# A change to a kernel

A Trainium2 kernel in raw Bass. Each change is traced through the code before it is run; then its result is given, and at the end why.

## The inputs

From the reference program:

~~~python
kernel_name = 'mk_metaformer_d4_conv_nhwc128_r4_2532b5'
~~~

The reference program's inputs, by name, type and shape:

~~~text
x: float32 [1, 128, 128, 32]
L0_conv_ln_in_w: float32 [32]
L0_conv_ln_in_b: float32 [32]
L0_conv_Wga: float32 [32, 32]
L0_conv_bga: float32 [32]
L0_conv_Wla: float32 [32, 32]
L0_conv_bla: float32 [32]
L0_conv_Wgb: float32 [32, 32]
L0_conv_bgb: float32 [32]
L0_conv_Wlb: float32 [32, 32]
L0_conv_blb: float32 [32]
L0_conv_ln_o_w: float32 [32]
L0_conv_ln_o_b: float32 [32]
L0_conv_Wgo: float32 [32, 32]
L0_conv_bgo: float32 [32]
L0_conv_Wlo: float32 [32, 32]
L0_conv_blo: float32 [32]
L0_ffn_gate_w: float32 [16, 32]
L0_ffn_gate_b: float32 [16]
L0_ffn_weight1: float32 [16, 33, 128]
L0_ffn_weight2: float32 [16, 129, 32]
L1_conv_mask: float32 [1, 128, 128]
L1_conv_w_ap: float32 [32, 32]
L1_conv_b_ap: float32 [32]
L1_conv_w_ag: float32 [32, 32]
L1_conv_b_ag: float32 [32]
L1_conv_w_bp: float32 [32, 32]
L1_conv_b_bp: float32 [32]
L1_conv_w_bg: float32 [32, 32]
L1_conv_b_bg: float32 [32]
L1_conv_w_g: float32 [32, 32]
L1_conv_b_g: float32 [32]
L1_conv_w_z: float32 [32, 32]
L1_conv_b_z: float32 [32]
L1_conv_ln_in_w: float32 [32]
L1_conv_ln_in_b: float32 [32]
L1_conv_ln_out_w: float32 [32]
L1_conv_ln_out_b: float32 [32]
L1_ffn_W: float32 [32, 32]
L1_ffn_V: float32 [32, 32]
L1_ffn_gamma: float32 [32]
L1_ffn_beta: float32 [32]
L2_conv_W: float32 [9, 32, 32]
L2_ffn_W: float32 [32, 32]
L2_ffn_V: float32 [32, 32]
L2_ffn_gamma: float32 [32]
L2_ffn_beta: float32 [32]
L3_conv_norm_g: float32 [32]
L3_conv_norm_b: float32 [32]
L3_conv_w1: float32 [32, 64]
L3_conv_b1: float32 [64]
L3_conv_w2: float32 [32, 64]
L3_conv_b2: float32 [64]
L3_conv_wg: float32 [32, 32]
L3_conv_bg: float32 [32]
L3_conv_onorm_g: float32 [32]
L3_conv_onorm_b: float32 [32]
L3_conv_wo: float32 [32, 32]
L3_conv_bo: float32 [32]
L3_ffn_router_w: float32 [32, 8]
L3_ffn_router_b: float32 [8]
L3_ffn_expert_w: float32 [8, 32, 32]
L3_ffn_expert_b: float32 [8, 32]
~~~

## The kernel

This version passes the check below. Parts that the changes do not touch are left out, as marked.

~~~python
from contextlib import ExitStack
import concourse.bass as bass
from concourse import mybir
from concourse.alu_op_type import AluOpType as ALU
F32 = mybir.dt.float32
I32 = mybir.dt.int32
BF16 = mybir.dt.bfloat16
ACT = mybir.ActivationFunctionType
AX = mybir.AxisListType
N = 128
C = 32
G, S = 4, 32
NC = N * C
GC = G * C
BANK = 512
Q = 8
LAG = 2
LOADS = 4
SQ = S // Q
E0, K0, H0 = 16, 8, 128
SEG = N // E0
SEGI = N // SEG
SEGT = SEGI * N
E3 = 8
TAPS = 9
CHUNK = 16
WARM = 12
ROUNDS = ((CHUNK - WARM, WARM, 0), (0, CHUNK, WARM))
STEPS = WARM + CHUNK
STREAMS = 2
NCH = NC // CHUNK
NS = NCH // STREAMS
NCH_N = N // CHUNK
NS_N = NCH_N // STREAMS
STREAM_ORDER = ((0, 1), (1, 0))
ROWCH = N // CHUNK
ROWS_S = ROWCH // STREAMS
GENERAL_ROUNDS = G * NCH - 1
GENERAL_SCANS = ROWCH - 1
EPS, EPS_C = 1e-5, 1e-6
TRIS = ("L0", "L1", "L3")
POOL_CONSTS = 11
DVE_CONSTS = 11
PAR_FIRST = 16 * 2
PAR_LOADS = 16 * 4
SCAN_COPIES = 36
FAR = 1.0e30
FIXED_TOL = 2.0 ** -22
PAR = {}
# ... lines 50 to 59 left out
NPAR = _at
ROW = {}
# ... lines 62 to 66 left out
NROW = _at
class Stage:
    def __init__(self, name, src, dst, scratch, eps, e2):
        self.name, self.s, self.at = name, {}, {}
        self.src, self.dst, self.scratch = src, dst, scratch
        self.eps, self.e2 = eps, e2
        self.ready = None
        self.function = None
        self.banks_free = []
        self.wbank = self.wcol = 0
def build(nc, x_d, par_d, row_d, mask_d, w1_d, w2_d, w2l_d, out_d):
    with ExitStack() as ctx:
        def sb(name, shape, dt=F32):
            return ctx.enter_context(nc.sbuf_tensor(name, shape, dt))
        def sem(name):
            return ctx.enter_context(nc.semaphore(name))
        XR = sb("x_rows", [N, NC])
        XC = sb("x_cols", [N, NC])
        Z = sb("z", [N, NC])
        SQR = sb("squares", [N, NC])
        ZT = sb("z_t", [GC, S, N])
        AB = sb("ab", [N, 2 * NC])
        AT = ZT
        GATE = sb("gate", [N, NC])
        SIG = sb("sig", [N, 2, 2 * GC])
        TMP = sb("tmp", [N, 2, 2 * BANK])
# ... lines 93 to 95 left out
        stats = sb("stats", [N, 4, N])
        ident = sb("ident", [N, N])
        d32 = sb("d32", [N, C])
        d16 = sb("d16", [N, E0])
        e16 = sb("e16", [E0, SEG, E0])
        m4 = sb("m4", [N, G])
        m8 = sb("m8", [N, SEG])
        cent = sb("cent", [GC, GC])
        same32 = sb("same32", [N, G, C])
        same16 = sb("same16", [N, SEG, E0])
        shift = sb("shift", [N, N])
        eps = sb("eps", [N, 4])
        onesf = sb("onesf", [1, N])
# ... lines 109 to 118 left out
        PSUM = ctx.enter_context(nc.psum_tensor("psum", [N, 8 * BANK], F32))
        def bank(b, cols=BANK, n=1):
            return PSUM[:, b * BANK:b * BANK + (n - 1) * BANK + cols]
        def blocks(t):
            return t[:, 0:NC].rearrange("p (g s c) -> p g s c", g=G, s=S)
        def pcol(name, rows=GC):
            a, n = PAR[name]
            return par[0:rows, a:a + n]
        def prow(name):
            a, n = ROW[name]
            return row[0:1, a:a + n]
# ... lines 130 to 135 left out
        const_dve = sem("const_dve")
        const_act = sem("const_act")
        X_LOADED = [[(x_in[q * LOADS // Q], 16)] for q in range(Q)]
# ... lines 139 to 150 left out
        def stage(name, kinds, own="", src=None, dst=None, scratch=None, eps=0, e2=0.0):
            L = Stage(name, src, dst, scratch, eps, e2)
            for kind in kinds.split():
                if kind not in shared:
                    shared[kind] = [0, {}]
                    for word in families[kind].split():
                        shared[kind][1][word.split(":")[0]] = sem(f"{kind}_{word.split(':')[0]}")
                before, sems = shared[kind]
                shared[kind][0] += 1
                for word in families[kind].split():
                    key, n = word.split(":")
                    L.s[key], L.at[key] = sems[key], before * int(n)
            for key in own.split():
                L.s[key], L.at[key] = sem(f"{name}_{key}"), 0
            return L
        def wait_all(eng, levels):
            for s, v in levels:
                eng.wait_ge(s, v)
        t0 = stage("L0", "norm weights ones tri", "at_ps at_act at_dve", src=XR, scratch=XC, eps=0, e2=EPS)
        v0 = stage("V0", "turn_x", src=XR, dst=XC)
# ... lines 171 to 174 left out
        v1 = stage("V1", "turn_x", src=XC, dst=XR)
        sc = stage("SC", "norm turn", "pads w_dve w_pool conv row0 row1 kept chk chk_ps flag g_conv g_row0 g_row1 g_turned"
                   " y_ps done", src=XR, eps=2, e2=0.0)
        v2 = stage("V2", "turn_x", src=XR, dst=XC)
        r2 = stage("R2", "norm turn rec", "g_ps g_y0 g_y1 g_edge_ps g_edge g_turned", src=XC, eps=1, e2=0.0)
        t3 = stage("L3", "norm weights ones tri", src=XC, scratch=XR, eps=0, e2=EPS)
        f3 = stage("F3", "norm ones turn", "w_dve w_pe rank hot rt_ps top diff sg e_ps e_mul e_half e_sum done", src=XC, eps=1, e2=0.0)
        x_done = lambda L: [(L.s["done"], L.at["done"] + S // 4)]
        x_chunks = lambda L: [[(L.s["done"], L.at["done"] + q + 1)] for q in range(Q)]
        turned = lambda L: [(L.s["act"], L.at["act"] + 4), (L.s["dve"], L.at["dve"] + 4)]
        t0.ready = X_LOADED
        v0.ready = x_done(t0)
        f0.ready = [turned(v0)] * Q
# ... lines 188 to 193 left out
        t3.ready = x_chunks(r2)
        f3.ready = x_chunks(t3)
        for L in (t0, t1, t3, f3):
            L.function = ACT.Sigmoid
        f0.function = ACT.Exp
        r1.banks_free = [(t1.s["o_mul"], t1.at["o_mul"] + S // 4)]
        t3.banks_free = x_done(r2)
        f3.early_banks_free = [(t3.s["o_mul"], t3.at["o_mul"] + S // 4 - 1)]
        f3.banks_free = [(t3.s["o_mul"], t3.at["o_mul"] + S // 4)]
        def ln_parts():
            return [stats[:, k, :].rearrange("p (q s g) -> p q s g", q=Q, g=G) for k in range(4)]
        def over_c(t):
            return t.unsqueeze(3).to_broadcast([N, SQ, G, C])
        def by_block(t):
            return t[:, 0:NC].rearrange("p (s g c) -> p s g c", g=G, s=S)
        LN_STEPS = Q + LAG + 2
        def ln_dve_step(dve, L, u):
            X4 = by_block(L.src) if L is sc else blocks(L.src).rearrange("p g s c -> p s g c")
            Z4, SQ4 = by_block(Z), by_block(SQR)
            SUM, MEAN, SS, RSTD = ln_parts()
            q, before, first = u, u - LAG, u - LAG - 1
            if 0 <= q < Q:
                wait_all(dve, L.ready[q])
                r = slice(SQ * q, SQ * (q + 1))
                dve.tensor_reduce(SUM[:, q], X4[:, r], AX.X, ALU.add).then_inc(L.s["sum"], 1)
            if 0 <= before < Q:
                dve.wait_ge(L.s["square"], L.at["square"] + before + 1)
# ... lines 221 to 225 left out
            if 0 <= first < Q:
                dve.wait_ge(L.s["std"], L.at["std"] + first + 1)
                dve.reciprocal(RSTD[:, first], SUM[:, first]).then_inc(L.s["rstd"], 1)
            if 0 <= q < Q:
                dve.wait_ge(L.s["mean"], L.at["mean"] + q + 1)
                dve.tensor_tensor(Z4[:, r], X4[:, r], over_c(MEAN[:, q]), ALU.subtract).then_inc(L.s["centred"], 1)
        def ln_act_step(act, L, u):
            Z4, SQ4 = by_block(Z), by_block(SQR)
            SUM, _, SS, _ = ln_parts()
            q = u - LAG
            if 0 <= q < Q:
                act.wait_ge(L.s["sumsq"], L.at["sumsq"] + q + 1)
                act.activation(SUM[:, q], SS[:, q], ACT.Sqrt, bias=eps[:, L.eps:L.eps + 1],
                               scale=(1.0 + L.e2) / C).then_inc(L.s["std"], 1)
                if q == Q - 1 and L.function is not None:
                    warm_table(act, L.function)
# ... lines 242 to 255 left out
        def ln_pool_step(pool, L, u):
            q = u - LAG - 1
            if 0 <= q < Q:
                Z4, r = by_block(Z), slice(SQ * q, SQ * (q + 1))
                pool.wait_ge(L.s["square"], L.at["square"] + q + 1)
                last_c = C
                if "one" in L.s:
                    last_c = C - 1
                    pool.memset(Z4[:, r, :, last_c:], 1.0).then_inc(L.s["one"], 1)
                pool.wait_ge(L.s["rstd"], L.at["rstd"] + q + 1)
                rstd = ln_parts()[3][:, q].unsqueeze(3).to_broadcast([N, SQ, G, last_c])
                pool.tensor_tensor(Z4[:, r, :, 0:last_c], Z4[:, r, :, 0:last_c], rstd, ALU.mult).then_inc(L.s["z"], 1)
        def ln_dve(dve, L):
            for u in range(LN_STEPS):
                ln_dve_step(dve, L, u)
        def ln_act(act, L):
            warm_table(act, ACT.Sqrt)
            act.wait_ge(const_pool, POOL_CONSTS)
            for u in range(LN_STEPS):
                ln_act_step(act, L, u)
        def ln_pool(pool, L):
            for u in range(LN_STEPS):
                ln_pool_step(pool, L, u)
        warmed = [0]
        def warm_table(act, function):
            k = warmed[0]
            warmed[0] += 1
            if k == 0:
                act.wait_ge(const_pool, POOL_CONSTS)
            act.activation(warm_out[:, k:k + 1], onesf[0:1, 0:1], function)
        def turn_pe(pe, L, b, src, ps="zt_ps", act="zt_act", dve="zt_dve"):
            if b >= 2:
                pe.wait_ge(L.s[dve if b % 2 else act], L.at[dve if b % 2 else act] + b // 2)
            for k in range(4):
                m = pe.transpose(bank(b % 2)[:, k * N:(k + 1) * N], src(4 * b + k), ident[:, :])
            m.then_inc(L.s[ps], 1)
        def turn_copy(eng, L, b, dst, done, ps="zt_ps"):
            eng.wait_ge(L.s[ps], L.at[ps] + b + 1)
            if b % 2:
                eng.tensor_copy(dst, bank(b % 2)).then_inc(L.s[done], 1)
            else:
                eng.activation(dst, bank(b % 2), ACT.Copy).then_inc(L.s[done], 1)
        def block_of(t):
            return lambda s: t[:, s * GC:(s + 1) * GC]
        def turn_z_pe(pe, L, b):
            pe.wait_ge(L.s["z"], L.at["z"] + b + 1)
            if "one" in L.s:
                pe.wait_ge(L.s["one"], L.at["one"] + b + 1)
            if b >= 2:
                pe.wait_ge(L.s["zt"], L.at["zt"] + b - 1)
            for k in range(4):
                m = pe.transpose(bank(b % 2)[:, k * N:(k + 1) * N], block_of(Z)(4 * b + k), ident[:, :])
            m.then_inc(L.s["zt_ps"], 1)
        def turn_all_z_pe(pe, L):
            for b in range(S // 4):
                turn_z_pe(pe, L, b)
        def consts_pool(pool):
            pool.memset(ident[:, :], 0.0).then_inc(const_pool, 1)
            pool.wait_ge(const_pool, 1)
            pool.affine_select(out=ident[:, :], in_=ident[:, :], compare_op=ALU.not_equal, fill=1.0, base=0,
# ... lines 316 to 320 left out
            for k, v in enumerate((EPS_C * EPS, EPS, EPS_C)):
                pool.memset(eps[:, k:k + 1], v).then_inc(const_pool, 1)
            pool.memset(onesf[:, :], 1.0).then_inc(const_pool, 1)
            pool.memset(last[:, :, 0:C - 1], 0.0).then_inc(const_pool, 1)
            pool.memset(last[:, :, C - 1:], 1.0).then_inc(const_pool, 1)
            pool.memset(gw[:, :, :], 0.0).then_inc(const_pool, 1)
        def consts_dve(dve):
            dve.wait_ge(const_pool, POOL_CONSTS)
            i3 = ident[:, :]
            dve.tensor_reduce(d32[:, :], i3.rearrange("p (g c) -> p c g", g=G), AX.X, ALU.add).then_inc(const_dve, 1)
            dve.tensor_reduce(m4[:, :], i3.rearrange("p (g c) -> p g c", g=G), AX.X, ALU.add).then_inc(const_dve, 1)
            dve.tensor_reduce(d16[:, :], i3.rearrange("p (s e) -> p e s", e=E0), AX.X, ALU.add).then_inc(const_dve, 1)
            dve.tensor_reduce(m8[:, :], i3.rearrange("p (s e) -> p s e", e=E0), AX.X, ALU.add).then_inc(const_dve, 1)
            dve.wait_ge(const_dve, 4)
            g_c = [N, G, C]
            dve.tensor_scalar(cent[:, :].rearrange("p (g c) -> p g c", g=G), m4[:, :].unsqueeze(2).to_broadcast(g_c),
                              -1.0 / C, None, ALU.mult).then_inc(const_dve, 1)
            dve.wait_ge(const_dve, 5)
            dve.tensor_tensor(cent[:, :], cent[:, :], ident[:, :], ALU.add).then_inc(const_dve, 1)
            dve.tensor_scalar(same32[:, :, :], d32[:, :].unsqueeze(1).to_broadcast(g_c), 1.0 / G, None, ALU.mult)\
                .then_inc(const_dve, 1)
            dve.tensor_copy(same16[:, :, :], d16[:, :].unsqueeze(1).to_broadcast([N, SEG, E0])).then_inc(const_dve, 1)
            dve.tensor_copy(e16[:, :, :], d16[0:E0, :].unsqueeze(1).to_broadcast([E0, SEG, E0])).then_inc(const_dve, 1)
            dve.tensor_scalar(fold[:, :].rearrange("p (g c) -> p g c", g=G), m4[:, :].unsqueeze(2).to_broadcast(g_c),
                              d32[:, C - 1:C], -1.0, ALU.mult, ALU.mult).then_inc(const_dve, 1)
            dve.wait_ge(const_dve, 10)
            dve.tensor_tensor(fold[:, :], fold[:, :], ident[:, :], ALU.add).then_inc(const_dve, 1)
        def fold_biases(pe, out, w, b, lnb_at=None, w0=None):
            pe.matmul(out, fold[:, :], w, start=True, stop=False)
            if lnb_at is not None:
                pe.matmul(out, lnb_at, w0, start=False, stop=False)
            return pe.matmul(out, last[0:1, :, :], b, start=False, stop=True)
        def by_groups(w, k):
            shape = [GC, k, G, C]
            return w.rearrange("p (k c) -> p k c", k=k).unsqueeze(2).to_broadcast(shape), \
                m4[:, :].unsqueeze(1).unsqueeze(3).to_broadcast(shape)
        TRI_W = 4
        def tri_weights1_dve(dve, L):
            l, sm = L.name, L.s["w_half"]
            dve.tensor_scalar(scaled[l][:, :], pcol(f"{l}_w"), pcol(f"{l}_lnw"), None, ALU.mult).then_inc(sm, 1)
            dve.tensor_scalar(wotmp[l][:, GC:], pcol(f"{l}_wo"), pcol(f"{l}_low"), None, ALU.mult).then_inc(sm, 1)
            dve.tensor_scalar(lnb_at[l][:, :], last[:, :, :].rearrange("p g c -> p (g c)"), pcol(f"{l}_lnb", C), None,
                              ALU.mult).then_inc(sm, 1)
            dve.wait_ge(sm, L.at["w_half"] + 2)
            dve.tensor_tensor(wotmp[l][:, 0:GC].rearrange("p (g c) -> p g c", g=G),
                              wotmp[l][:, GC:].unsqueeze(1).to_broadcast([GC, G, C]),
                              m4[:, :].unsqueeze(2).to_broadcast([GC, G, C]), ALU.mult).then_inc(sm, 1)
        def tri_weights2_dve(dve, L):
            l, sm = L.name, L.s["w_dve"]
            dve.wait_ge(L.s["w_pe"], L.at["w_pe"] + 1)
            w, m = by_groups(bank(L.wbank)[:, 0:5 * C], 5)
            dve.tensor_tensor(wp[l][:, :, :].rearrange("p k (g c) -> p k g c", g=G), w, m, ALU.mult).then_inc(sm, 1)
            dve.tensor_copy(bo[l][:, :], bank(L.wbank)[:, 160:192]).then_inc(sm, 1)
            dve.tensor_copy(wo[l][:, 0, :], bank(L.wbank)[:, 192:320]).then_inc(sm, 1)
            dve.tensor_copy(wo[l][:, 1, :], cent[:, :]).then_inc(sm, 1)
        def tri_weights_pe(pe, L):
            l = L.name
            pe.wait_ge(const_dve, DVE_CONSTS)
            pe.wait_ge(L.s["w_half"], L.at["w_half"] + TRI_W)
            pe.matmul(bank(L.wbank)[:, 160:192], pcol(f"{l}_lob", C).to_broadcast([C, N]), pcol(f"{l}_wo", C),
                      start=True, stop=False)
            pe.matmul(bank(L.wbank)[:, 160:192], onesf[:, :], prow(f"{l}_bo"), start=False, stop=True)
            pe.matmul(bank(L.wbank)[:, 192:320], cent[:, :], wotmp[l][:, 0:GC], start=True, stop=True)
            fold_biases(pe, bank(L.wbank)[:, 0:5 * C], scaled[l][:, :], prow(f"{l}_b"), lnb_at[l][:, :], pcol(f"{l}_w", C))\
                .then_inc(L.s["w_pe"], 1)
        LIN = BANK // 2
        TRI_LN = 5
        KB = [2, 3, 4, 5]
        GB = [6, 7]
        def tri_pe(pe, L):
# ... lines 391 to 405 left out
            for b in range(S // 4):
                turn_z_pe(pe, L, b)
                if b == ahead:
                    pe.wait_ge(L.s["w_dve"], L.at["w_dve"] + TRI_W)
                    wait_all(pe, L.banks_free)
                if ahead <= b < ahead + 4:
# ... lines 412 to 431 left out
            def out_project(b):
                pe.wait_ge(L.s["kt"], L.at["kt"] + b + 1)
                if b >= 3:
                    pe.wait_ge(L.s["o_mul"], L.at["o_mul"] + b - 2)
                for k in range(4):
                    m = pe.matmul(PSUM[:, (2 + 2 * (b % 3)) * BANK + k * 2 * GC:(2 + 2 * (b % 3)) * BANK + (k + 1) * 2 * GC],
                                  ZT[:, 4 * b + k, :], wo[l][:, :, :], start=True, stop=True)
                m.then_inc(L.s["o_ps"], 1)
# ... lines 440 to 450 left out
        def o_bank(b):
            o = (2 + 2 * (b % 3)) * BANK
            return PSUM[:, o:o + 2 * BANK].rearrange("p (s w f) -> p s w f", s=4, w=2)
        def k_copy(eng, L, b):
            eng.wait_ge(L.s["k_ps"], L.at["k_ps"] + b + 1)
            out = Z[:, :].rearrange("p (s g c) -> p c g s", g=G, c=C)[:, 4 * b:4 * b + 4]
            src = bank(KB[b % 4]).rearrange("p (c g s) -> p c g s", c=4, g=G)
            if b % 2:
                eng.tensor_copy(out, src).then_inc(L.s["k_dve"], 1)
            else:
                eng.activation(out, src, ACT.Copy).then_inc(L.s["k_act"], 1)
# ... lines 462 to 477 left out
            def out_square(b):
                act.wait_ge(L.s["o_ps"], L.at["o_ps"] + b + 1)
                act.activation(SQR[:, b * BANK:(b + 1) * BANK].rearrange("p (s f) -> p s f", s=4),
                               o_bank(b)[:, :, 1, :], ACT.Square).then_inc(L.s["o_sq"], 1)
            def out_deviation(b):
                act.wait_ge(L.s["o_sum"], L.at["o_sum"] + b + 1)
                act.activation(stats[:, 0, 16 * b:16 * b + 16], stats[:, 2, 16 * b:16 * b + 16], ACT.Sqrt,
                               bias=eps[:, 1:2], scale=1.0 / C).then_inc(L.s["o_std"], 1)
# ... lines 486 to 495 left out
        def tri_dve(dve, L, after, between={}):
            to_ab = AB[:, :].rearrange("p (a c g s) -> p a g s c", a=2, c=C, g=G)
            def gate_bias(b):
                cols = slice(b * BANK, (b + 1) * BANK)
                dve.wait_ge(L.s["gate"], L.at["gate"] + b + 1)
                dve.tensor_tensor(L.scratch[:, cols].rearrange("p (n c) -> p n c", c=C),
                                  GATE[:, cols].rearrange("p (n c) -> p n c", c=C),
                                  bo[L.name][:, :].unsqueeze(1).to_broadcast([N, 16, C]), ALU.mult)\
                    .then_inc(L.s["xg"], 1)
# ... lines 505 to 525 left out
            def out_sum(b):
                dve.wait_ge(L.s["o_sq"], L.at["o_sq"] + b + 1)
                dve.tensor_reduce(stats[:, 2, 16 * b:16 * b + 16],
                                  SQR[:, b * BANK:(b + 1) * BANK].rearrange("p (n c) -> p n c", c=C), AX.X, ALU.add)\
                    .then_inc(L.s["o_sum"], 1)
            def out_inverse(b):
                dve.wait_ge(L.s["o_std"], L.at["o_std"] + b + 1)
                dve.reciprocal(stats[:, 3, 16 * b:16 * b + 16], stats[:, 0, 16 * b:16 * b + 16]).then_inc(L.s["o_rstd"], 1)
            def out_gate(b):
                dve.wait_ge(L.s["o_rg"], L.at["o_rg"] + b + 1)
                if b >= 2:
                    dve.wait_ge(L.s["done"], L.at["done"] + b - 1)
                dve.tensor_tensor(TMP[:, b % 2, 0:BANK].rearrange("p (s f) -> p s f", s=4), o_bank(b)[:, :, 0, :],
                                  GATE[:, b * BANK:(b + 1) * BANK].rearrange("p (s f) -> p s f", s=4), ALU.mult)\
                    .then_inc(L.s["o_mul"], 1)
# ... lines 541 to 549 left out
        def tri_pool(pool, L, after):
            X4 = blocks(L.src)
            XB = L.scratch
            def add_x(b):
                x = XB[:, b * BANK:(b + 1) * BANK].rearrange("p (s g c) -> p s g c", s=4, g=G)
                pool.wait_ge(L.s["xg"], L.at["xg"] + b + 1)
                pool.tensor_tensor(x, x, X4[:, :, 4 * b:4 * b + 4, :].rearrange("p g s c -> p s g c"), ALU.add)\
                    .then_inc(L.s["xb"], 1)
# ... lines 558 to 589 left out
        def turn_x_pe(pe, V):
            src = V.src[:, :].rearrange("p (n c) -> p c n", c=C)
            wait_all(pe, V.ready)
            for b in range(C // 4):
                if b >= 4:
                    pe.wait_ge(V.s["dve" if b % 2 else "act"], V.at["dve" if b % 2 else "act"] + b // 2 - 1)
                for k in range(4):
                    m = pe.transpose(bank(b % 4)[:, k * N:(k + 1) * N], src[:, 4 * b + k, :], ident[:, :])
                m.then_inc(V.s["ps"], 1)
        def turn_x_copy(eng, V, odd):
            dst = V.dst[:, :].rearrange("p (n c) -> p c n", c=C)
            for b in range(odd, C // 4, 2):
                eng.wait_ge(V.s["ps"], V.at["ps"] + b + 1)
                src = bank(b % 4).rearrange("p (c n) -> p c n", c=4)
                if odd:
                    eng.tensor_copy(dst[:, 4 * b:4 * b + 4, :], src).then_inc(V.s["dve"], 1)
                else:
                    eng.activation(dst[:, 4 * b:4 * b + 4, :], src, ACT.Copy).then_inc(V.s["act"], 1)
        LOG = AB[:, 0:SEGT + K0]
        REPL = AB[:, SEGT + K0:2 * (SEGT + K0)]
        PROB = SQR[:, 0:SEGT]
        WGT = SQR[:, SEGT:2 * SEGT]
        WT = GATE[:, 0:SEGI * N].rearrange("p (i f) -> p i f", i=SEGI)
        PM = TMP[:, 0, 0:SEG * C].rearrange("p (s c) -> p s c", s=SEG)
        best = sb("best", [N, 4 * K0])
        top = sb("top", [N, 6, K0])
# ... lines 616 to 624 left out
        def f0_weights_dve(dve):
            v = gw[:, :, :].rearrange("p q (b r e) -> p q b r e", b=G, r=2)
            for q in range(2):
                dve.tensor_tensor(v[:, q, :, q, :], pcol("gate").unsqueeze(1).to_broadcast([GC, G, E0]),
                                  m4[:, :].unsqueeze(2).to_broadcast([GC, G, E0]), ALU.mult).then_inc(f0.s["w_dve"], 1)
        def f0_pe(pe):
            L = f0
# ... lines 632 to 652 left out
            def pool_rows(b):
                name = "wt_dve" if b % 2 else "wt_act"
                pe.wait_ge(L.s[name], L.at[name] + b // 2 + 1)
                for i in range(4 * b, 4 * b + 4):
                    m = pe.matmul(bank(7)[:, 128:128 + SEG * C], WT[:, i, :], zi[:, i], start=(i == 0), stop=(i == SEGI - 1))
                return m
# ... lines 659 to 698 left out
        def f0_act(act):
            L = f0
# ... lines 701 to 716 left out
        def f0_pool(pool):
            pool.memset(LOG[:, SEGT:], -FAR).then_inc(f0.s["pad"], 1)
            pool.wait_ge(f0.s["pad"], 1)
            pool.memset(hid[C:C + 1, 0, :], 1.0).then_inc(f0.s["pad"], 1)
            pool.wait_ge(f0.s["pad"], 2)
        def f0_dve(dve):
            L = f0
# ... lines 724 to 801 left out
        Y = AB[:, 0:(N + 1) * S].rearrange("p (n s) -> p n s", s=S)
# ... lines 803 to 812 left out
        for L in (r1, r2):
            rec_w[L.name] = {k: sb(f"{L.name}_{k}", [GC, GC]) for k in ("wbd", "wraw", "vt")}
            rec_w[L.name] |= {"wbn": wbn, "wbnt": wbnt}
        def rec_weights1_dve(dve, L):
            W = rec_w[L.name]
            for name, key in (("W", "wbd"), ("VT", "vt")):
                dve.tensor_tensor(W[key][:, :].rearrange("p (g c) -> p g c", g=G),
                                  pcol(f"{L.name}_{name}").unsqueeze(1).to_broadcast([GC, G, C]),
                                  m4[:, :].unsqueeze(2).to_broadcast([GC, G, C]), ALU.mult).then_inc(L.s["w_half"], 1)
        def rec_weights2_dve(dve, L):
            dve.wait_ge(L.s["w_pe"], L.at["w_pe"] + 1)
            dve.tensor_copy(rec_w[L.name]["wraw"][:, :], bank(L.wbank)[:, L.wcol:L.wcol + GC]).then_inc(L.s["w_dve"], 1)
        def rec_weights_pe(pe, L):
            pe.wait_ge(L.s["w_half"], L.at["w_half"] + 2)
            pe.transpose(bank(L.wbank)[:, L.wcol:L.wcol + GC], rec_w[L.name]["wbd"][:, :], ident[:, :])\
                .then_inc(L.s["w_pe"], 1)
        ZTIME = ZT[:, :, :].rearrange("p s f -> p (s f)").rearrange("p (n s) -> p n s", s=S)
        def chunks(t, off, h):
            return t[:, bass.ds(off + h * NS_N * CHUNK, NS_N, CHUNK), :]
        def rec_step(pe, L, off, k, h):
            W, o = rec_w[L.name], bank(2 * h + k, NS)
            return (pe.matmul(o, W["wbnt"][:, :], chunks(ZTIME, off, h), start=True, stop=False),
                    lambda: pe.matmul(o, W["vt"][:, :], chunks(Y, off, h), start=False, stop=True))
        def rec_pe(pe, L):
            W = rec_w[L.name]
            def turn_y(b):
                for s in range(4 * b, 4 * b + 4):
                    m = pe.transpose(bank(4 + b % 4)[:, s % 4 * N:(s % 4 + 1) * N], Y[:, 1:, s], ident[:, :])
                return m
# ... lines 842 to 932 left out
        def rec_pool(pool, L):
            pool.wait_ge(L.s["z"], L.at["z"] + Q)
            for h in range(STREAMS):
                pool.memset(chunks(Y, CHUNK - WARM, h), 0.0).then_inc(L.s[f"step_y{h}"], 1)
        def set_flag(dve, L, differences):
            dve.wait_ge(L.s["chk_ps"], L.at["chk_ps"] + 1)
            dve.tensor_reduce(flag_f[:, :], differences, AX.X, ALU.max).then_inc(L.s["flag"], 1)
            dve.wait_ge(L.s["flag"], L.at["flag"] + 1)
            dve.tensor_scalar(flag_i[:, :], flag_f[:, :], FIXED_TOL, None, ALU.is_gt).then_inc(L.s["flag"], 1)
        def rec_dve(dve, L, after):
            W = rec_w[L.name]
# ... lines 944 to 1002 left out
        NB = N // G
        ROWB = NB + 2
        RIN = GATE[:, :].rearrange("p (i n) -> p i n", i=N)
        SCN = AB[:, 0:(N + 1) * ROWB].rearrange("p (i n) -> p i n", n=ROWB)
# ... lines 1007 to 1024 left out
        def scan_rows(t, off, h):
            return t[:, bass.ds(off + h * ROWS_S * CHUNK, ROWS_S, CHUNK), :]
        def scan_pool(pool):
            L = sc
            pool.wait_ge(L.s["z"], L.at["z"] + Q)
            pool.memset(SCN[:, 0, :], 0.0).then_inc(L.s["pads"], 1)
            pool.memset(SCN[:, 1:, 0:ROWB:ROWB - 1], 0.0).then_inc(L.s["pads"], 1)
            pool.wait_ge(L.s["zt"], L.at["zt"] + NB // 4)
            for h in range(STREAMS):
                pool.tensor_copy(scan_rows(SCN[:, :, 1:1 + NB], CHUNK - WARM, h), scan_rows(RIN, CHUNK - WARM - 1, h))\
                    .then_inc(L.s[f"row{h}"], 1)
        def scan_pe(pe):
            L = sc
# ... lines 1038 to 1040 left out
            def turn_rows(b):
                for n in range(4 * b, 4 * b + 4):
                    m = pe.transpose(bank(4 + b % 4)[:, n % 4 * N:(n % 4 + 1) * N], SCN[:, 1:, 1 + n], ident[:, :])
                return m
            def step(off, h):
                for b in range(3):
                    m = pe.matmul(bank(2 + h, ROWS_S * NB), toep[:, b, :, :], scan_rows(SCN[:, :, b:b + NB], off, h),
                                  start=(b == 0), stop=(b == 2))
                return m
# ... lines 1050 to 1062 left out
            pe.wait_ge(L.s["chk"], L.at["chk"] + 2)
            pe.transpose(bank(1)[0:1, 0:GC], mv[:, 10:11], ident[:, :]).then_inc(L.s["chk_ps"], 1)
            turn_rows(2).then_inc(L.s["y_ps"], 1)
            turn_rows(3).then_inc(L.s["y_ps"], 1)
# ... lines 1067 to 1082 left out
            for b in range(4, NB // 4):
                pe.wait_ge(L.s["done"], L.at["done"] + b - 3)
                turn_rows(b).then_inc(L.s["y_ps"], 1)
        def scan_dve(dve):
            L = sc
            dve.wait_ge(L.s["zt"], L.at["zt"] + NB // 4)
            def row_step(off, h):
                return dve.scalar_tensor_tensor(
                    out=scan_rows(SCN[:, :, 1:1 + NB], off + 1, h),
                    in0=bank(2 + h, ROWS_S * NB).rearrange("p (k n) -> p k n", n=NB), scalar=0.0,
                    in1=scan_rows(RIN, off, h), op0=ALU.max, op1=ALU.add)
            for h in range(STREAMS):
                dve.wait_ge(L.s[f"row{h}"], L.at[f"row{h}"] + 1)
            for r, (first, steps, before) in enumerate(ROUNDS):
# ... lines 1097 to 1101 left out
                for k in range(steps):
                    for h in range(STREAMS):
                        dve.wait_ge(L.s["conv"], L.at["conv"] + 2 * (before + k) + h + 1)
                        row_step(first + k, h).then_inc(L.s[f"row{h}"], 1)
            dve.wait_ge(L.s["row0"], L.at["row0"] + STEPS + 1)
            dve.wait_ge(L.s["row1"], L.at["row1"] + STEPS + 1)
            dve.tensor_tensor(differ.rearrange("p (k n) -> p k n", n=NB), kept, ends, ALU.subtract)\
                .then_inc(L.s["chk"], 1)
            dve.wait_ge(L.s["chk"], L.at["chk"] + 1)
            dve.tensor_reduce(mv[:, 10:11], differ, AX.X, ALU.max, apply_absolute_value=True).then_inc(L.s["chk"], 1)
            set_flag(dve, L, bank(1)[0:1, 0:GC])
            for h in range(STREAMS):
# ... lines 1114 to 1123 left out
                dve.wait_ge(L.s["g_turned"], L.at["g_turned"] + 1)
            for b in range(NB // 4):
                dve.wait_ge(L.s["y_ps"], L.at["y_ps"] + b + 1)
                x = XR[:, b * BANK:(b + 1) * BANK]
                dve.tensor_tensor(x, x, bank(4 + b % 4), ALU.add).then_inc(L.s["done"], 1)
        wr = sb("wr", [GC, G, E3])
        we = sb("we", [GC, E3, G, C])
        rank = sb("rank", [N, E3], BF16)
        NE = N * E3
        RT = [AB[:, k * NE:(k + 1) * NE].rearrange("p (n e) -> p n e", e=E3) for k in range(8)]
        M1, M2, DIF, W1S, W2S = (SQR[:, k * N:(k + 1) * N] for k in range(5))
        ranks16 = sb("ranks16", [N, 2, N, E3], BF16)
        rmax16 = sb("rmax16", [N, 2, N], BF16)
        RANK1, RANK2, R1M, R2M = ranks16[:, 0], ranks16[:, 1], rmax16[:, 0], rmax16[:, 1]
        HALF = Z[:, 0:2 * BANK].rearrange("p (h f) -> p h f", h=2)
        F3_LOGITS_READ = 6
        LOGITS = bank(2, n=2).rearrange("p (n e) -> p n e", e=E3)
        def f3_bank(s):
            return 2 + 2 * ((s + 1) % 3)
        F3_COLS = E3 + E3 * C
        def f3_weights_pool(pool):
            for e in range(E3):
                pool.memset(rank[:, e:e + 1], float(E3 - e)).then_inc(f3.s["rank"], 1)
        def f3_weights_dve(dve):
            L = f3
            dve.wait_ge(L.s["w_pe"], L.at["w_pe"] + 1)
            src = bank(L.wbank)
            dve.tensor_tensor(wr[:, :, :], src[:, 0:E3].unsqueeze(1).to_broadcast([GC, G, E3]),
                              m4[:, :].unsqueeze(2).to_broadcast([GC, G, E3]), ALU.mult).then_inc(L.s["w_dve"], 1)
            w, m = by_groups(src[:, E3:F3_COLS], E3)
            dve.tensor_tensor(we[:, :, :, :], w, m, ALU.mult).then_inc(L.s["w_dve"], 1)
        def f3_weights_pe(pe):
            a, b = PAR["router"][0], ROW["router_b"][0]
            fold_biases(pe, bank(f3.wbank)[:, 0:F3_COLS], par[:, a:a + F3_COLS], row[0:1, b:b + F3_COLS])\
                .then_inc(f3.s["w_pe"], 1)
        def f3_pe(pe):
            L = f3
            pe.wait_ge(L.s["w_dve"], L.at["w_dve"] + 2)
            def route(b):
                pe.wait_ge(L.s["zt"], L.at["zt"] + b + 1)
                for s in range(4 * b, 4 * b + 4):
                    m = pe.matmul(bank(2 + s // 16)[:, s % 16 * G * E3:(s % 16 + 1) * G * E3], ZT[:, s, :], wr[:, :, :],
                                  start=True, stop=True)
                return m
            for b in range(S // 4):
                turn_z_pe(pe, L, b)
                if b == 5:
                    wait_all(pe, L.early_banks_free)
                    for a in range(b - 1):
                        route(a)
                if b >= 5:
                    route(b - 1)
            wait_all(pe, L.banks_free)
            route(7).then_inc(L.s["rt_ps"], 1)
            for s in range(S):
                if s == 2:
                    pe.wait_ge(L.s["top"], L.at["top"] + F3_LOGITS_READ)
                if s >= 3:
                    pe.wait_ge(L.s["e_mul"], L.at["e_mul"] + s - 2)
                for h in range(2):
                    o = bank(f3_bank(s) + h)
                    e = slice(4 * h, 4 * h + 4)
                    m = pe.matmul(o, ZT[:, s, :], we[:, e, :, :], start=True, stop=True)
                m.then_inc(L.s["e_ps"], 1)
        def f3_act(act):
            L = f3
            act.wait_ge(L.s["diff"], L.at["diff"] + 1)
            act.activation(W1S, DIF, ACT.Sigmoid).then_inc(L.s["sg"], 1)
            act.activation(W2S, DIF, ACT.Sigmoid, scale=-1.0).then_inc(L.s["sg"], 1)
        def f3_dve(dve):
            L = f3
            n = [0]
            sm = L.s["top"]
            def then(ins):
                n[0] += 1
                ins.then_inc(sm, 1)
                dve.wait_ge(sm, n[0])
            def per_e(t):
                return t.unsqueeze(2).to_broadcast([N, N, E3])
            ranks = rank[:, :].unsqueeze(1).to_broadcast([N, N, E3])
            dve.wait_ge(L.s["rank"], L.at["rank"] + E3)
            dve.wait_ge(L.s["rt_ps"], L.at["rt_ps"] + 1)
            def choose(logits, m, rm, hot, r, second=False):
                then(dve.tensor_reduce(m, logits, AX.X, ALU.max))
                if second:
                    dve.tensor_tensor(DIF, M1, M2, ALU.subtract).then_inc(L.s["diff"], 1)
                then(dve.tensor_tensor(r, logits, per_e(m), ALU.is_equal))
                then(dve.tensor_tensor(r, r, ranks, ALU.mult))
                then(dve.tensor_reduce(rm, r, AX.X, ALU.max))
                then(dve.tensor_tensor(hot, r, per_e(rm), ALU.is_equal))
            choose(LOGITS, M1, R1M, RT[1], RANK1)
            then(dve.scalar_tensor_tensor(out=RT[2], in0=RT[1], scalar=-FAR, in1=LOGITS, op0=ALU.mult, op1=ALU.add))
            choose(RT[2], M2, R2M, RT[3], RANK2, second=True)
            dve.wait_ge(L.s["sg"], L.at["sg"] + 2)
            then(dve.tensor_tensor(RT[3], RT[3], per_e(W2S), ALU.mult))
            dve.wait_ge(L.s["hot"], L.at["hot"] + 1)
            then(dve.tensor_tensor(RT[4], RT[5], RT[3], ALU.add))
            wts = RT[4].rearrange("p (s g) e -> p s e g", g=G)
            def weigh(s):
                dve.wait_ge(L.s["e_ps"], L.at["e_ps"] + s + 1)
                if s >= 2:
                    dve.wait_ge(L.s["e_half"], L.at["e_half"] + s - 1)
                o = f3_bank(s) * BANK
                dve.tensor_tensor(TMP[:, s % 2, :].rearrange("p (e g c) -> p e g c", e=E3, g=G),
                                  PSUM[:, o:o + 2 * BANK].rearrange("p (e g c) -> p e g c", e=E3, g=G),
                                  wts[:, s].unsqueeze(3).to_broadcast([N, E3, G, C]), ALU.mult).then_inc(L.s["e_mul"], 1)
            def total(s):
                dve.wait_ge(L.s["e_half"], L.at["e_half"] + s + 1)
                dve.tensor_reduce(GATE[:, s * GC:(s + 1) * GC],
                                  HALF[:, s % 2, :].rearrange("p (e f) -> p f e", e=E3 // 2), AX.X, ALU.add)\
                    .then_inc(L.s["e_sum"], 1)
            for s in range(S):
                weigh(s)
                if 1 <= s < S - 1:
                    total(s - 1)
            dve.wait_ge(L.s["e_mul"], L.at["e_mul"] + S)
            dve.tensor_reduce(GATE[:, (S - 1) * GC:S * GC], TMP[:, (S - 1) % 2, :].rearrange("p (e f) -> p f e", e=E3),
                              AX.X, ALU.add).then_inc(L.s["e_sum"], 1)
            total(S - 2)
            dve.wait_ge(L.s["e_sum"], L.at["e_sum"] + S)
            dve.wait_ge(L.s["done"], L.at["done"] + S // 4 - 1)
            f3_add(dve, S // 4 - 1)
        def f3_add(eng, b):
            x = blocks(XC)[:, :, 4 * b:4 * b + 4, :].rearrange("p g s c -> p s g c")
            eng.tensor_tensor(x, x, GATE[:, b * BANK:(b + 1) * BANK].rearrange("p (s g c) -> p s g c", s=4, g=G),
                              ALU.add).then_inc(f3.s["done"], 1)
        def f3_pool(pool):
            L = f3
            pool.wait_ge(L.s["sg"], L.at["sg"] + 1)
            pool.tensor_tensor(RT[5], RT[1], W1S.unsqueeze(2).to_broadcast([N, N, E3]), ALU.mult).then_inc(L.s["hot"], 1)
            for s in range(S - 1):
                pool.wait_ge(L.s["e_mul"], L.at["e_mul"] + s + 1)
                if s >= 2:
                    pool.wait_ge(L.s["e_sum"], L.at["e_sum"] + s - 1)
                pool.tensor_tensor(HALF[:, s % 2, :], TMP[:, s % 2, 0:BANK], TMP[:, s % 2, BANK:], ALU.add)\
                    .then_inc(L.s["e_half"], 1)
                if s > 4 and s % 4 == 1:
                    pool.wait_ge(L.s["e_sum"], L.at["e_sum"] + s - 1)
                    f3_add(pool, s // 4 - 1)
        for L, b, col in ((t0, 2, 0), (t1, 2, 0), (t3, 3, 0), (f3, 4, 0), (r1, 5, 0), (r2, 5, GC)):
            L.wbank, L.wcol = b, col
        def later_weights_pe(pe):
            tri_weights_pe(pe, t1)
            tri_weights_pe(pe, t3)
            f3_weights_pe(pe)
            rec_weights_pe(pe, r1)
            rec_weights_pe(pe, r2)
        def later_weights_dve(dve):
            tri_weights2_dve(dve, t1)
            tri_weights2_dve(dve, t3)
            f3_weights_dve(dve)
            rec_weights2_dve(dve, r1)
            rec_weights2_dve(dve, r2)
        block = ctx.enter_context(nc.Block())
        @block.sync
        def _(sp):
            X4, D4 = blocks(XR), x_d.rearrange("i (g s) c -> i g (s c)", g=G)
            for q in range(LOADS):
                if q == 1:
                    sp.dma_start(par[:, :], par_d).then_inc(par_first, 16)
                    sp.dma_start(row[:, :], row_d).then_inc(par_first, 16)
                f = slice(q * NC // G // LOADS, (q + 1) * NC // G // LOADS)
                sp.dma_start(XR[:, :].rearrange("p (g f) -> p g f", g=G)[:, :, f], D4[:, :, f]).then_inc(x_in[q], 16)
            sp.dma_start(mask[:, :], mask_d).then_inc(par_in, 16)
            sp.dma_start(w1[:, :, :], w1_d).then_inc(par_in, 16)
            sp.dma_start(w2[:, :, :], w2_d).then_inc(par_in, 16)
            sp.dma_start(w2l[:, :], w2l_d).then_inc(par_in, 16)
            out4 = out_d.rearrange("(g s) j c -> j g s c", g=G)
            XC4 = blocks(XC)
            for b in range(S // 4):
                sp.wait_ge(f3.s["done"], f3.at["done"] + b + 1)
                for g in range(G):
                    sp.dma_start(out4[:, g, 4 * b:4 * b + 4, :], XC4[:, g, 4 * b:4 * b + 4, :]).then_inc(out_stored, 16)
            sp.wait_ge(out_stored, 16 * G * (S // 4))
        @block.gpsimd
        def _(pool):
            consts_pool(pool)
# ... lines 1301 to 1375 left out
def packed(inputs, np):
    def col(a, rows=N):
        a = np.asarray(a).reshape(-1, 1)
        return np.tile(a, (rows // a.shape[0], 1))
    def mat(a):
        return np.tile(np.asarray(a), (G, 1))
    L0, L1, L3, F0, F3 = "L0_conv_", "L1_conv_", "L3_conv_", "L0_ffn_", "L3_ffn_"
# ... lines 1383 to 1396 left out
    rows = [i[L0 + n] for n in ("bga", "bgb", "bla", "blb", "bgo")]
# ... lines 1398 to 1410 left out
def kernel(**inputs):
# ... lines 1412 to 1416 left out
    for name, a in packed(inputs, _np).items():
        a = _np.ascontiguousarray(a)
        arrays[f"in_{name}_dram"] = a
        args.append(nc.dram_tensor(f"in_{name}_dram", a.shape, mybir.dt.from_np(a.dtype), kind="ExternalInput").ap())
    out = nc.dram_tensor("out_0_dram", (N, N, C), F32, kind="ExternalOutput").ap()
# ... lines 1422 to 1425 left out
~~~

## The check

Each version is built for the chip and then run in the instruction-level simulator with its race detector on. The run must end, and the outputs must be finite and agree with the reference within bounds. A version can fail by a data race, a semaphore race, a deadlock, NaN or inf, wrong values, a read of memory that it has not written, or a refusal by the build. The simulator fills memory that was never written with NaN and refuses most reads of bytes that still belong to an earlier tile.

## Change 1, to the kernel above

~~~diff
--- before.py
+++ after.py
@@ -22,6 +22,7 @@
 SEGI = N // SEG
 SEGT = SEGI * N
 E3 = 8
+HALF_ROWS = G * C // 2
 TAPS = 9
 CHUNK = 16
 WARM = 12
@@ -40,7 +41,7 @@
 EPS, EPS_C = 1e-5, 1e-6
 TRIS = ("L0", "L1", "L3")
 POOL_CONSTS = 11
-DVE_CONSTS = 11
+DVE_CONSTS = 12
 PAR_FIRST = 16 * 2
 PAR_LOADS = 16 * 4
 SCAN_COPIES = 36
@@ -99,6 +100,7 @@
         d16 = sb("d16", [N, E0])
         e16 = sb("e16", [E0, SEG, E0])
         m4 = sb("m4", [N, G])
+        m2 = sb("m2", [N, 2])
         m8 = sb("m8", [N, SEG])
         cent = sb("cent", [GC, GC])
         same32 = sb("same32", [N, G, C])
@@ -198,7 +200,7 @@
         f0.function = ACT.Exp
         r1.banks_free = [(t1.s["o_mul"], t1.at["o_mul"] + S // 4)]
         t3.banks_free = x_done(r2)
-        f3.early_banks_free = [(t3.s["o_mul"], t3.at["o_mul"] + S // 4 - 1)]
+        f3.early_banks_free = [(t3.s["o_mul"], t3.at["o_mul"] + S // 4 - 2)]
         f3.banks_free = [(t3.s["o_mul"], t3.at["o_mul"] + S // 4)]
         def ln_parts():
             return [stats[:, k, :].rearrange("p (q s g) -> p q s g", q=Q, g=G) for k in range(4)]
@@ -345,6 +347,7 @@
                               d32[:, C - 1:C], -1.0, ALU.mult, ALU.mult).then_inc(const_dve, 1)
             dve.wait_ge(const_dve, 10)
             dve.tensor_tensor(fold[:, :], fold[:, :], ident[:, :], ALU.add).then_inc(const_dve, 1)
+            dve.tensor_tensor(m2[:, :], m4[:, 0:2], m4[:, 2:4], ALU.add).then_inc(const_dve, 1)
         def fold_biases(pe, out, w, b, lnb_at=None, w0=None):
             pe.matmul(out, fold[:, :], w, start=True, stop=False)
             if lnb_at is not None:
@@ -1127,7 +1130,7 @@
                 x = XR[:, b * BANK:(b + 1) * BANK]
                 dve.tensor_tensor(x, x, bank(4 + b % 4), ALU.add).then_inc(L.s["done"], 1)
         wr = sb("wr", [GC, G, E3])
-        we = sb("we", [GC, E3, G, C])
+        we = sb("we", [GC, 2, E3 * C])
         rank = sb("rank", [N, E3], BF16)
         NE = N * E3
         RT = [AB[:, k * NE:(k + 1) * NE].rearrange("p (n e) -> p n e", e=E3) for k in range(8)]
@@ -1135,11 +1138,17 @@
         ranks16 = sb("ranks16", [N, 2, N, E3], BF16)
         rmax16 = sb("rmax16", [N, 2, N], BF16)
         RANK1, RANK2, R1M, R2M = ranks16[:, 0], ranks16[:, 1], rmax16[:, 0], rmax16[:, 1]
-        HALF = Z[:, 0:2 * BANK].rearrange("p (h f) -> p h f", h=2)
+        EPAIRS = S // 2
+        SUM_LAG = 2
+        WEIGHED = GATE[:, :].rearrange("p (k f) -> p k f", k=4)
+        HALVES = Z[:, :].rearrange("p (j e k f) -> p j e k f", j=4, e=E3 // 2, k=2)
         F3_LOGITS_READ = 6
-        LOGITS = bank(2, n=2).rearrange("p (n e) -> p n e", e=E3)
-        def f3_bank(s):
-            return 2 + 2 * ((s + 1) % 3)
+        LOGITS = bank(6, n=2).rearrange("p (n e) -> p n e", e=E3)
+        def f3_out(s):
+            if s % 2:
+                return PSUM[:, 4 * BANK:6 * BANK].rearrange("p (g e c) -> p e g c", g=G, e=E3)
+            return PSUM[:, 0:G * BANK].rearrange("p (g f) -> p g f", g=G)[:, :, 0:E3 * C]\
+                .rearrange("p g (e c) -> p e g c", e=E3)
         F3_COLS = E3 + E3 * C
         def f3_weights_pool(pool):
             for e in range(E3):
@@ -1150,8 +1159,8 @@
             src = bank(L.wbank)
             dve.tensor_tensor(wr[:, :, :], src[:, 0:E3].unsqueeze(1).to_broadcast([GC, G, E3]),
                               m4[:, :].unsqueeze(2).to_broadcast([GC, G, E3]), ALU.mult).then_inc(L.s["w_dve"], 1)
-            w, m = by_groups(src[:, E3:F3_COLS], E3)
-            dve.tensor_tensor(we[:, :, :, :], w, m, ALU.mult).then_inc(L.s["w_dve"], 1)
+            dve.tensor_tensor(we[:, :, :], src[:, E3:F3_COLS].unsqueeze(1).to_broadcast([GC, 2, E3 * C]),
+                              m2[:, :].unsqueeze(2).to_broadcast([GC, 2, E3 * C]), ALU.mult).then_inc(L.s["w_dve"], 1)
         def f3_weights_pe(pe):
             a, b = PAR["router"][0], ROW["router_b"][0]
             fold_biases(pe, bank(f3.wbank)[:, 0:F3_COLS], par[:, a:a + F3_COLS], row[0:1, b:b + F3_COLS])\
@@ -1162,7 +1171,7 @@
             def route(b):
                 pe.wait_ge(L.s["zt"], L.at["zt"] + b + 1)
                 for s in range(4 * b, 4 * b + 4):
-                    m = pe.matmul(bank(2 + s // 16)[:, s % 16 * G * E3:(s % 16 + 1) * G * E3], ZT[:, s, :], wr[:, :, :],
+                    m = pe.matmul(bank(6 + s // 16)[:, s % 16 * G * E3:(s % 16 + 1) * G * E3], ZT[:, s, :], wr[:, :, :],
                                   start=True, stop=True)
                 return m
             for b in range(S // 4):
@@ -1175,16 +1184,39 @@
                     route(b - 1)
             wait_all(pe, L.banks_free)
             route(7).then_inc(L.s["rt_ps"], 1)
-            for s in range(S):
-                if s == 2:
-                    pe.wait_ge(L.s["top"], L.at["top"] + F3_LOGITS_READ)
-                if s >= 3:
-                    pe.wait_ge(L.s["e_mul"], L.at["e_mul"] + s - 2)
-                for h in range(2):
-                    o = bank(f3_bank(s) + h)
-                    e = slice(4 * h, 4 * h + 4)
-                    m = pe.matmul(o, ZT[:, s, :], we[:, e, :, :], start=True, stop=True)
+            def expert(s):
+                if s >= 2:
+                    pe.wait_ge(L.s["e_mul"], L.at["e_mul"] + s - 1)
+                if s % 2:
+                    for h in range(2):
+                        rows = slice(h * HALF_ROWS, (h + 1) * HALF_ROWS)
+                        m = pe.matmul(bank(4 + h), ZT[rows, s, :], we[rows, :, :], start=True, stop=True)
+                else:
+                    for g in range(G):
+                        rows = slice(g * C, (g + 1) * C)
+                        m = pe.matmul(bank(g, E3 * C), ZT[rows, s, :], we[rows, g % 2, :], start=True, stop=True)
                 m.then_inc(L.s["e_ps"], 1)
+            def add_up(j, first):
+                if j < 0:
+                    return
+                if first:
+                    pe.wait_ge(L.s["e_half"], L.at["e_half"] + 2 * j + 2)
+                    if j == 0:
+                        pe.wait_ge(L.s["top"], L.at["top"] + F3_LOGITS_READ)
+                    if j >= 2:
+                        pe.wait_ge(L.s["done"], L.at["done"] + j - 1)
+                for e in (0, 1) if first else (2, 3):
+                    m = pe.matmul(bank(6 + j % 2, 2 * GC), ident[:, :], HALVES[:, j % 4, e, :, :], start=(e == 0), stop=(e == 3))
+                if not first:
+                    m.then_inc(L.s["e_sum"], 1)
+            for j in range(EPAIRS):
+                expert(2 * j)
+                add_up(j - SUM_LAG, True)
+                expert(2 * j + 1)
+                add_up(j - SUM_LAG, False)
+            for j in range(EPAIRS - SUM_LAG, EPAIRS):
+                add_up(j, True)
+                add_up(j, False)
         def f3_act(act):
             L = f3
             act.wait_ge(L.s["diff"], L.at["diff"] + 1)
@@ -1221,45 +1253,38 @@
             wts = RT[4].rearrange("p (s g) e -> p s e g", g=G)
             def weigh(s):
                 dve.wait_ge(L.s["e_ps"], L.at["e_ps"] + s + 1)
-                if s >= 2:
-                    dve.wait_ge(L.s["e_half"], L.at["e_half"] + s - 1)
-                o = f3_bank(s) * BANK
-                dve.tensor_tensor(TMP[:, s % 2, :].rearrange("p (e g c) -> p e g c", e=E3, g=G),
-                                  PSUM[:, o:o + 2 * BANK].rearrange("p (e g c) -> p e g c", e=E3, g=G),
+                if s >= 4:
+                    dve.wait_ge(L.s["e_half"], L.at["e_half"] + s - 3)
+                dve.tensor_tensor(WEIGHED[:, s % 4, :].rearrange("p (e g c) -> p e g c", e=E3, g=G), f3_out(s),
                                   wts[:, s].unsqueeze(3).to_broadcast([N, E3, G, C]), ALU.mult).then_inc(L.s["e_mul"], 1)
-            def total(s):
-                dve.wait_ge(L.s["e_half"], L.at["e_half"] + s + 1)
-                dve.tensor_reduce(GATE[:, s * GC:(s + 1) * GC],
-                                  HALF[:, s % 2, :].rearrange("p (e f) -> p f e", e=E3 // 2), AX.X, ALU.add)\
-                    .then_inc(L.s["e_sum"], 1)
-            for s in range(S):
-                weigh(s)
-                if 1 <= s < S - 1:
-                    total(s - 1)
+            def add_pair(j):
+                if j < 0:
+                    return
+                dve.wait_ge(L.s["e_sum"], L.at["e_sum"] + j + 1)
+                x = blocks(XC)[:, :, 2 * j:2 * j + 2, :].rearrange("p g s c -> p s g c")
+                dve.tensor_tensor(x, x, bank(6 + j % 2, 2 * GC).rearrange("p (s g c) -> p s g c", s=2, g=G), ALU.add)\
+                    .then_inc(L.s["done"], 1)
+            for j in range(EPAIRS):
+                weigh(2 * j)
+                weigh(2 * j + 1)
+                add_pair(j - SUM_LAG)
             dve.wait_ge(L.s["e_mul"], L.at["e_mul"] + S)
-            dve.tensor_reduce(GATE[:, (S - 1) * GC:S * GC], TMP[:, (S - 1) % 2, :].rearrange("p (e f) -> p f e", e=E3),
-                              AX.X, ALU.add).then_inc(L.s["e_sum"], 1)
-            total(S - 2)
-            dve.wait_ge(L.s["e_sum"], L.at["e_sum"] + S)
-            dve.wait_ge(L.s["done"], L.at["done"] + S // 4 - 1)
-            f3_add(dve, S // 4 - 1)
-        def f3_add(eng, b):
-            x = blocks(XC)[:, :, 4 * b:4 * b + 4, :].rearrange("p g s c -> p s g c")
-            eng.tensor_tensor(x, x, GATE[:, b * BANK:(b + 1) * BANK].rearrange("p (s g c) -> p s g c", s=4, g=G),
-                              ALU.add).then_inc(f3.s["done"], 1)
+            half_sum(dve, S - 1)
+            for j in range(EPAIRS - SUM_LAG, EPAIRS):
+                add_pair(j)
+        def half_sum(eng, s):
+            halves = WEIGHED[:, s % 4, :].rearrange("p (a e f) -> p a e f", a=2, f=GC)
+            eng.tensor_tensor(HALVES[:, s // 2 % 4, :, s % 2, :], halves[:, 0], halves[:, 1], ALU.add)\
+                .then_inc(f3.s["e_half"], 1)
         def f3_pool(pool):
             L = f3
             pool.wait_ge(L.s["sg"], L.at["sg"] + 1)
             pool.tensor_tensor(RT[5], RT[1], W1S.unsqueeze(2).to_broadcast([N, N, E3]), ALU.mult).then_inc(L.s["hot"], 1)
             for s in range(S - 1):
                 pool.wait_ge(L.s["e_mul"], L.at["e_mul"] + s + 1)
-                if s >= 2:
-                    pool.wait_ge(L.s["e_sum"], L.at["e_sum"] + s - 1)
-                pool.tensor_tensor(HALF[:, s % 2, :], TMP[:, s % 2, 0:BANK], TMP[:, s % 2, BANK:], ALU.add)\
-                    .then_inc(L.s["e_half"], 1)
-                if s > 4 and s % 4 == 1:
-                    pool.wait_ge(L.s["e_sum"], L.at["e_sum"] + s - 1)
-                    f3_add(pool, s // 4 - 1)
+                if s >= 8:
+                    pool.wait_ge(L.s["e_sum"], L.at["e_sum"] + s // 2 - 3)
+                half_sum(pool, s)
         for L, b, col in ((t0, 2, 0), (t1, 2, 0), (t3, 3, 0), (f3, 4, 0), (r1, 5, 0), (r2, 5, GC)):
             L.wbank, L.wcol = b, col
         def later_weights_pe(pe):
@@ -1291,7 +1316,7 @@
             out4 = out_d.rearrange("(g s) j c -> j g s c", g=G)
             XC4 = blocks(XC)
             for b in range(S // 4):
-                sp.wait_ge(f3.s["done"], f3.at["done"] + b + 1)
+                sp.wait_ge(f3.s["done"], f3.at["done"] + 2 * b + 2)
                 for g in range(G):
                     sp.dma_start(out4[:, g, 4 * b:4 * b + 4, :], XC4[:, g, 4 * b:4 * b + 4, :]).then_inc(out_stored, 16)
             sp.wait_ge(out_stored, 16 * G * (S // 4))
~~~

### Trace

1. The hunks in order.
- `HALF_ROWS = 64`; `DVE_CONSTS` 11 to 12; new SBUF `m2` [128,2].
- `f3.early_banks_free` lowers t3's `o_mul` level from 7 to 6.
- `consts_dve` gains a 12th instruction, which writes `m2`.
- `we` becomes [128,2,256]. `WEIGHED` lies over `GATE` (4 slots of 1024) and `HALVES` over `Z` (4 slots of 4x2x128). `LOGITS` and `route` move to banks 6 and 7. `f3_out` names banks 0-3 (even s) or 4-5 (odd s).
- `f3_weights_dve` builds `we` from `m2`.
- `f3_pe` gets `expert(s)` and `add_up(j, first)`, the second accumulating in bank 6+j%2. Semaphores: `e_ps`, `e_mul`, `e_half`, `top`, `done`, `e_sum`.
- `f3_dve` gets `weigh`, `add_pair` and one `half_sum(dve, 31)`. `total` and `f3_add` go away. `f3_pool` runs `half_sum` for s = 0..30.
- The SP store waits for `done` at 2b+2.

2. Is `m2` written and ordered? It reads `m4` after `dve.wait_ge(const_dve, 10)`, and `m4` is the second of those ten. `f3_weights_dve` reads `m2` after `w_pe`. PE issues that behind `pe.wait_ge(const_dve, DVE_CONSTS)`, now 12, in `tri_weights_pe`, and twelve increments exist. The value is 1 where k equals the row's group mod 2. Ordered and right.

3. Does the expert matmul give the right products?
- Odd s, half h: rows 64h..64h+63 against `we[rows, :, :]`, 512 columns into bank 4+h. Column block k keeps only rows of group 2h+k. `f3_out` reads g at 256-column steps from bank 4, so g = 2h+k matches.
- Even s: 32 rows of group g, with `we[rows, g % 2, :]` equal to the plain weights there, 256 columns into bank g; `f3_out` steps one bank per g.
- Each output is at most 512 fp32. Row starts 0/32/64/96 are positions the Trainium skill allows (TensorE), and concurrent row tiles go to different banks, which its PSUM page requires.

4. Are the PSUM banks free?
- t3's `o_bank(b)` is 2+2(b%3): b=5 uses 6,7; b=6 uses 2,3; b=7 uses 4,5. `o_mul` at 6 means b=5 was consumed, so banks 6 and 7 are free for `route`. ACT's square of that bank feeds `o_sum`, ahead of the gate multiply; the middle of that chain is partly left out.
- Experts 0 and 1 (banks 0-5) come after `wait_all(pe, L.banks_free)` at 8 and after `route(7)`, which waits for all eight `zt` copies.
- Expert s ≥ 2 waits `e_mul` ≥ s-1, so `weigh(s-2)` has read the same banks: s=2 needs 1, s=31 needs 30.
- `add_up(0)` overwrites the logits after `top` ≥ 6. `choose` makes five counts, and the `scalar_tensor_tensor` reading `LOGITS` is the sixth. The second `choose` reads `RT[2]`.
- `add_up(j)` waits `done` ≥ j-1, meaning `add_pair(j-2)` has read that bank.

5. Is `GATE` or `Z` still in use when the new views write? The last DVE reads of `GATE` raise `o_mul`, which PE awaited before `e_ps`, and `weigh` awaits `e_ps`. Z's transposes come before `route(7)` on PE, hence before the first `e_mul` that lets Pool write `HALVES`. Both reuses are held.

6. Slot reuse. `weigh(s)` waits `e_half` ≥ s-3, so `half_sum(s-4)` has read slot s%4: s=4 needs 1, s=31 needs 28. `HALVES` slot j%4 was read by `add_up(j-4)`; Pool waits `e_sum` ≥ s//2-3, which for s=8 is 1 and for s=30 is 12. DVE's s=31 needs 12 and has 14 from `add_pair(13)`. Its own input is covered by `dve.wait_ge(L.s["e_mul"], L.at["e_mul"] + S)`.

7. Can the loops lock up? In PE round j, `expert(2j)` needs `weigh(2j-2)`, and `add_up(j-2)` needs Pool through s=2j-3 and `add_pair(j-4)`. DVE round j needs experts 2j and 2j+1, and then `e_sum` = j-1, issued after `expert(2j+1)`. Round 0 skips both guards; round 2 uses `e_half` 2 and `top` 6; round 15 uses `e_half` 28 and `done` 12. No wait points forward.

8. Values. `half_sum` adds experts e and e+4, and four identity matmuls add the four halves. Columns come out as (s g c), as `add_pair` reads them. Sixteen `add_pair` calls raise `done` to 16, which the last store's 2·7+2 matches.

9. Who raises `e_half`? Pool raises it 31 times (s=0..30), and DVE raises it once through `half_sum(dve, S - 1)`. Is DVE's count ordered behind Pool's last ones?
- Before it, DVE has waited `e_half` ≥ 28 in `weigh(31)`, `e_sum` ≥ 14 in `add_pair(13)`, and its own `e_mul` ≥ 32.
- `e_sum` = 14 means `add_up(13)`, which waited for `e_half` ≥ 28. So DVE knows only that Pool finished s=0..27.
- s=28, 29 and 30 may all be pending on Pool when DVE raises the semaphore.

10. Which wait can that reach? In the tail, `add_up(14, True)` waits for `e_half` ≥ 30 and reads `HALVES[:, 2]`, written by s=28 and s=29. Thirty counts can be Pool's s=0..29, or Pool's s=0..28 plus DVE's s=31. In the second case PE reads the k=1 half of slot 2 while Pool's s=29 is still to write it. PE's `done` ≥ 13 comes from `add_pair(12)`, which brings nothing about s=28 or 29. `add_up(15)` at 32 needs every count and is safe.

11. Does typical timing hide it? DVE runs two 1024-column multiplies and an `add_pair` after s=29's input is ready, so Pool usually finishes 29 first and the values would be right. No wait enforces that, and Pool and DVE are separate instruction streams. The removed code waited `done` ≥ `S // 4 - 1` before DVE's last increment of a semaphore shared with Pool; the new `e_half` increment has no such wait.

12. Forecast: banks, slots, shapes and values close. The open place is `e_half`, raised by Pool and by DVE with no order between s=28..30 and s=31, while PE's wait at 30 can be met by either set. The race detector should report it as a semaphore race; the data race on `HALVES` slot 2 is its consequence and ranks second.

Verdict before the run: it fails with a semaphore race (chance of passing: 14 in 100).

### Result

The version failed with a semaphore race.

~~~text
SemaphoreRace: DVE (I-3982) increments semaphore 243:F3_e_half from 31 to 32 and is not ordered after PE (I-6791)'s wait for it >= 30, which can be met by Pool (I-701) (incremented it to 29), Pool (I-704) (incremented it to 30) and also by Pool (I-701) (incremented it to 29) and this update: on hardware the wait may pass after either.
~~~

## Trying a fix

Steps 9 and 10 found it. I-3982 is `half_sum(dve, S - 1)` taking `e_half` from 31 to 32; I-6791 is `add_up(14, True)` waiting for 30. I-701 and I-704, counts 29 and 30, are Pool's s=28 and s=29. DVE needs Pool's 31 counts first.

~~~diff
--- before.py
+++ after.py
@@ -1270,4 +1270,5 @@
                 add_pair(j - SUM_LAG)
             dve.wait_ge(L.s["e_mul"], L.at["e_mul"] + S)
+            dve.wait_ge(L.s["e_half"], L.at["e_half"] + S - 1)
             half_sum(dve, S - 1)
             for j in range(EPAIRS - SUM_LAG, EPAIRS):
~~~

Before DVE's increment only Pool raises `e_half`, so a wait for 31 proves that s=0..30 are finished. DVE's update then follows every count that PE's wait for 30 uses. Pool's s=30 needs `e_mul` 31 and `e_sum` 12, both already reached when DVE waits, so no cycle forms. Counts and space stay the same. The remaining risk is a second fault in the new PSUM or SBUF reuse, which the first report may have hidden. Chance of passing: 88 in 100.

The patched version passed the check.

The pass confirms that the added wait puts Pool's increments before DVE's; the patched version was not run on a chip. It cures the fault. "DVE needs Pool's 31 counts first" is too strong: 30 would do, since PE's wait counts 30 and the later wait for 32 needs all. The overlap of DVE's last `half_sum` with Pool's last ones is given up. Letting Pool run s = 31 too would also mend it.

## Why change 1 failed

The rule comes from the message: one wait must not be open to different sets of increments. A later increment is safe behind the wait, or behind the increments that it counted. Before the change `e_half` was Pool's alone.

A chip could be harmed: the Trainium skill (architecture overview) has engines run in parallel, synchronised only through semaphores, so PE could read slot 2 while it still holds pair 10's half.

The trace in hindsight. The forecast was right, and by the right cause: steps 9 and 10 decided it.

One step is false. Step 11 says "two 1024-column multiplies and an `add_pair`" follow s = 29's input. After `weigh(29)` DVE runs `add_pair(12)`, `weigh(30)`, `weigh(31)` and `add_pair(13)`, so two `add_pair` calls. The conclusion stands.

The second fault named, the read of `HALVES` slot 2, cannot happen in the patched version: 30 can come only from Pool, as DVE raises `e_half` after Pool's 31. Its pass also supports the closings of steps 2 to 8 in the simulator. Step 4 rested partly on left-out `tri` lines, as it said.

To carry over. When a change lets a second engine raise a semaphore that another engine raises in a loop, check for each wait below the full count whether the new increment can stand in for a loop increment still pending.
